# A change to a kernel

A Trainium2 kernel in raw Bass. Each change is traced through the code before it is run; then its result is given, and at the end why.

## The kernel

This version passes the check below. Parts that the changes do not touch are left out, as marked.

~~~python
import concourse.bass as bass
from concourse import mybir
from contextlib import ExitStack
F32 = mybir.dt.float32
F32R = mybir.dt.float32r
I32 = mybir.dt.int32
ALU = mybir.AluOpType
ACT = mybir.ActivationFunctionType
AX = mybir.AxisListType.X
P = 128
L, NB = 4, 512
TOK = L * NB
HID = 1024
KC = HID // P
QT = NB // P
NT = TOK // P
DM, DIN, DST, NH, HD, TAPS = 128, 256, 16, 4, 64, 7
# ... lines 18 to 20 left out
INTER = 3584
NKV = 1601
LAT = 64
KCHUNK = [402, 400, 400, 399]
KSTART = [0, 402, 802, 1202]
CW = 402
CSTART = [0, 402, 804, NKV - CW]
NCH = L * len(CSTART)
CXR = 3
# ... lines 30 to 34 left out
NXC = L * QT * CONV
NSZ = L * QT * DIN
KEYS_AT = 5
CN_STEPS = (6, 7)
NKT = -(-NKV // P)
KPAD = NKT * P
# ... lines 41 to 43 left out
HEADS = 16
# ... lines 45 to 57 left out
def mixer(nc, d, ctxT, wkv_in, wqd_in, wqk_in, wv_in, kvd, cq, ident, shared, x1):
    with ExitStack() as ctx:
        def sb(name, shape, dt=F32):
            return ctx.enter_context(nc.sbuf_tensor(name, shape, dt))
# ... lines 62 to 84 stand in the diff
        wx = sb("a_wx", [P, CONV])
# ... lines 86 to 93 left out
        alog = sb("a_alog", [P, NH])
# ... lines 95 to 100 left out
        g1 = sb("a_g1", [P, 1])
        gates = sb("a_gates", [P, 2])
        u = sb("a_u", [P, TOK])
        xmid = sb("a_xmid", [P, TOK])
# ... lines 105 to 123 left out
        wkv = sb("a_wkv", [P, KC, LAT])
        wqd = sb("a_wqd", [P, KC, P])
        xT = xst[:, 0, :].rearrange("p (j c k) -> p j c k", j=2, c=KC)
        cx = sb("a_cx", [P, CXR, KC, CW])
        kv = sb("a_kv", [P, 2, 2, CW // 2])
# ... lines 129 to 137 left out
        X, (E, U1, R, M) = flat(dt[:, :, :, :]), [flat(sp[:, k, :, :, :]) for k in range(4)]
# ... lines 139 to 141 left out
        CHUNKS = [(l, b) for b in MIXES for l in reversed(range(L))]
# ... lines 143 to 149 stand in the diff
            for dst, src in ((ident, d["ident"]), (wzd, d["wzd"]), (alog, d["alog"].partition_broadcast(P)),
                             (dtb, d["dtb"].partition_broadcast(P)), (g1, d["g1"].partition_broadcast(P)),
                             (wx, d["wx"]), (cw, d["cw"].partition_broadcast(P)), (cb, d["cb"].broadcast_to([2, CONV])),
                             (dres, d["dres"].partition_broadcast(P)), (fcd, d["fcd"])):
                Q.dma_start(dst[:], src).then_inc(small, 16)
            for l in range(2, L):
                Q.dma_start(quarter(l), d["xT"][:, :, l * NB:(l + 1) * NB]).then_inc(xin[l + 1], 16)
            for dst, src in ((nw, d["nw"]), (wo, d["wo"]), (wup, d["wup"]), (bup, d["bup"].partition_broadcast(P))):
                Q.dma_start(dst[:], src).then_inc(small_late, 16)
            Q.wait_ge(s_down, L)
            def residual(t):
# ... lines 161 to 168 stand in the diff
                    for z in range(2):
                        seen = 4 * CW - NKV if j % 4 == 3 and z == 0 else 0
                        k0 = CSTART[j % 4] + z * CW // 2
                        Q.dma_start(kvd[j // 4, :, k0 + seen:k0 + CW // 2],
                                    kv[z * LAT:(z + 1) * LAT, pair % 2, j % 2, seen:CW // 2]).then_inc(s_kvout[pair % 2], 16)
            for j in range(NCH):
                if j >= CXR:
                    Q.wait_ge(s_cmm, j - CXR + 1)
                if j >= 5 and j % 2:
                    store_context((j - 5) // 2)
                Q.dma_start(cx[:, j % CXR, :, :], ctxT[j // 4, :, :, CSTART[j % 4]:CSTART[j % 4] + CW]).then_inc(s_cin[j % CXR], 16)
            for pair in range(NCH // 2 - 2, NCH // 2):
# ... lines 181 to 187 stand in the diff
                Q.dma_start(keys["kv"][z * LAT:(z + 1) * LAT, 0:NKV], kvd[0, :, :]).then_inc(s_kin, 16)
# ... lines 189 to 192 left out
            for r in range(RING):
# ... lines 194 to 204 stand in the diff
                    ins = T.matmul(ps[4 + l][:, :], wd[:, c, :], quarter(l)[:, c, :], start=(c == 0), stop=(c == KC - 1))
                ins.then_inc(s_down, 1)
            T.wait_ge(small, 10 * 16)
            T.wait_ge(s_gelu, 1)
            def gates(i, t):
# ... lines 210 to 249 left out
            def turn(i, n):
                b = OUTS[n]
                for z in range(2):
# ... lines 253 to 258 left out
                    elif z:
                        T.wait_ge(s_cev, 4 * i + 1)
# ... lines 261 to 267 left out
            def project_out(i, n):
                T.wait_ge(s_turned, i * 2 * QT + 2 * n + 2)
# ... lines 270 to 276 stand in the diff
            for i in range(2):
                if i:
                    T.wait_ge(s_u, QT)
                    T.wait_ge(s_cev, 4)
# ... lines 281 to 293 stand in the diff
                    if k + AHEAD < NT:
# ... lines 295 to 342 left out
            def turn_keys(k):
# ... lines 344 to 349 left out
                    for rows, tile in key_tiles(keys["kv"], t):
                        ins = T.matmul(ps[7][rows, at:at + LAT], tile, ident[0:LAT, 0:LAT], start=True, stop=True)
                ins.then_inc(s_cnp, 1)
            for t in range(NT + 4):
# ... lines 354 to 358 left out
                    turn_back(t - 3)
# ... lines 360 to 375 stand in the diff
                    S.wait_ge(s_kvout[pair % 2], 64 * (pair // 2))
                S.copy(kv[:, pair % 2, :, :], ps[PAIR_BANK[pair]][:, 0:CW].rearrange("p (j k) -> p j k", j=2)).then_inc(s_cev, 1)
            for i in range(2):
# ... lines 379 to 384 left out
                    S.activation(xc[:, l, b, :], ps[4 + k % 4][:, 0:CONV], ACT.Silu).then_inc(s_xc, 1)
# ... lines 386 to 397 stand in the diff
                    t = l * QT + b
                    S.wait_ge(s_tr, i * NT + k + 1)
                    S.copy(xst[:, :, t * P:(t + 1) * P],
# ... lines 401 to 504 left out
        def vector():
            n = 0
            def own(ins):
                nonlocal n
                n += 1
# ... lines 510 to 516 stand in the diff
            keep_input(1)
            V.wait_ge(small, 10 * 16)
            V.tensor_single_scalar(alog[:, :], alog[:, :], 85.0, ALU.min).then_inc(s_prep, 1)
# ... lines 520 to 523 left out
            own(V.tensor_tensor(cb[:, :], cb[:, :], cbh[:, :].bitcast(F32), ALU.subtract))
            for j in range(L):
                V.tensor_tensor(wt[:, j, :], wx[:, :], cw[:, L - 1 - j, :], ALU.mult)
            V.wait_ge(s_own, n)
            own(V.tensor_scalar(cb[:, :], cb[:, :], ident[0:2, 1:2], None, ALU.mult))
# ... lines 529 to 537 stand in the diff
            keep_input(3)
            for i in range(2):
                for t in range(NT):
                    l, b = t // QT, t % QT
                    V.wait_ge(s_sz, i * NT + t + 1)
                    V.tensor_tensor(dt[:, l, b, :].rearrange("p (a h) -> p a h", a=2),
                                    ps[t % 4][:, DIN:ZD].rearrange("p (a h) -> p a h", a=2),
                                    dtb[:, :].unsqueeze(1).broadcast_to([P, 2, NH]), ALU.add).then_inc(s_dt, 1)
                if i == 0:
                    V.wait_ge(small_late, 4 * 16)
# ... lines 548 to 557 stand in the diff
                V.wait_ge(s_own, n)
                V.tensor_tensor(U1, U1, M, ALU.add)
                own(V.tensor_tensor(R, R, M, ALU.add))
                V.wait_ge(s_own, n)
                V.reciprocal(U1, U1)
                own(V.tensor_tensor(R, R, E, ALU.mult))
                V.wait_ge(s_own, n)
                V.tensor_tensor(R, R, U1, ALU.mult)
                own(V.tensor_single_scalar(M, X, 0.0, ALU.max))
                V.wait_ge(s_own, n)
                own(V.tensor_tensor(X, M, R, ALU.add))
# ... lines 569 to 577 stand in the diff
                    return da[:, r, :, half * NH:(half + 1) * NH]
# ... lines 579 to 608 left out
                def mix(k, between=()):
                    b = OUTS[k]
                    V.wait_ge(s_diag, i * QT + k + 1)
                    for s in range(L):
                        xs = xc[:, s, b, 0:DIN].rearrange("p (h e) -> p h e", h=NH).unsqueeze(1).broadcast_to([P, L, NH, HD])
                        ws = mm[:, b, :, s, :].unsqueeze(3).broadcast_to([P, L, NH, HD])
                        dst = (y[:, :, b, :] if s == 0 else tmp[:, :, :]).rearrange("p t (h e) -> p t h e", h=NH)
# ... lines 616 to 644 left out
            def project(t):
                nonlocal n
                r = t % RING
                V.wait_ge(s_bup, t + 1)
                V.wait_ge(s_up, t + 1)
                for k in range(2):
                    sl = slice(k * 512, (k + 1) * 512)
                    V.scalar_tensor_tensor(out=xr[:, r, sl], in0=xr[:, r, sl], scalar=2.0, in1=ps[2 * (t % 2) + k][:, :],
                                           op0=ALU.mult, op1=ALU.add).then_inc(s_res, 1)
                for k in range(2):
                    V.wait_ge(s_res, 2 * t + k + 1)
                    own(V.bn_stats(stats[:, r, k, :], xr[:, r, k * 512:(k + 1) * 512]))
                V.wait_ge(s_own, n)
                if t >= RING:
                    V.wait_ge(s_out, t - RING + 1)
                own(V.bn_aggr(mv[:, r, :], stats[:, r, :, :].rearrange("p a b -> p (a b)")))
                V.wait_ge(s_own, n)
                V.tensor_scalar(rstd[:, r:r + 1], mv[:, r, 1:2], 1e-5, None, ALU.add).then_inc(s_var, 1)
            def normalise(t):
# ... lines 664 to 667 left out
                V.tensor_scalar(nmr[:, r:r + 1], mv[:, r, 0:1], rstd[:, r:r + 1], -1.0,
                                ALU.mult, ALU.mult).then_inc(s_nmr, 1)
            for t in range(NT):
                project(t)
                if t:
# ... lines 673 to 683 stand in the diff
                G.wait_ge(xres[t % RING], 16 * (t // RING + 1))
                G.tensor_tensor(xr[:, t % RING, :], xr[:, t % RING, :], bup[:, :], ALU.add).then_inc(s_bup, 1)
# ... lines 686 to 692 left out
NHEAD = L * HEADS
UNITS = QT
NU = NHEAD * UNITS
# ... lines 696 to 699 left out
# ... lines 700 to 710 stand in the diff
LN_VAR, ROOT_PAIR, ROOT_STEPS, LN_PAIR, STORE_PAIR = 31, 17, 3, 20, 23
WEIGH_AT = 6
# ... lines 713 to 718 stand in the diff
def ring_events():
    out = [("project", 0, 0)]
    for k in range(NU + OUT_AT):
        if k % 8 == 5 and k + 3 < NU:
            out.append(("project", (k + 3) // 4, 0))
# ... lines 724 to 732 left out
def attention(nc, d, kvd, cq, ident, shared, raw, wint, x1, x2):
    with ExitStack() as ctx:
        def sb(name, shape, dt=F32):
            return ctx.enter_context(nc.sbuf_tensor(name, shape, dt))
        def sem(name):
            return ctx.enter_context(nc.semaphore("b_" + name))
        T, V, S, G, Q = nc.tensor, nc.vector, nc.scalar, nc.gpsimd, nc.sync
        kin = [sem(f"kin{b}") for b in range(L)]
# ... lines 741 to 747 stand in the diff
        s_tr, s_pe = sem("tr"), sem("pe")
# ... lines 749 to 761 stand in the diff
        qs = [sb(f"b_qs{j}", [P, 2, NB], F32R) for j in range(2)]
        pr = [sb(f"b_pr{j}", [P, KPAD]) for j in range(2)]
        tn = [sb(f"b_tn{j}", [P, 4, 2, SEG]) for j in range(2)]
# ... lines 765 to 770 stand in the diff
# ... lines 771 to 780 left out
        mi = ctx.enter_context(nc.psum_tensor("b_mi", [P, 512], F32))
# ... lines 782 to 788 left out
        def moved(eng, p):
            eng.wait_ge(s_move[p % 2], len(BY_DMA) * 16 * (p // 2 + 1))
            eng.wait_ge(s_block, len(BY_POOL) * (p + 1))
            eng.wait_ge(s_cross, len(BY_SCALAR) * (p + 1))
        def bank_free(eng, ev):
# ... lines 794 to 800 stand in the diff
                    eng.wait_ge(s_cn, 2 * (g - 1) + e + 1)
                else:
                    eng.wait_ge(s_yo, g + 1)
        def sync():
            def exchange(p):
                s = p % 2
                Q.wait_ge(s_tt, 2 * p + 2)
                if p >= MOVES:
                    Q.wait_ge(s_pv, p - MOVES + 1)
                for a, c in BY_DMA:
                    Q.dma_start(pt[p % MOVES][32 * c:32 * c + 32, a, :, :].rearrange("p t e -> p (t e)"),
# ... lines 812 to 827 stand in the diff
# ... lines 828 to 832 left out
            def load_rows(b, q):
# ... lines 834 to 859 stand in the diff
                if b >= 0 and b + 2 < L and QT <= n < 2 * QT:
                    load_rows(b + 2, n - QT)
            def late(early):
# ... lines 863 to 871 left out
        def tensor():
# ... lines 873 to 882 left out
            def project(g):
                ev = ("project", g, 0)
                bank_free(T, ev)
                b, h = g // HEADS, g % HEADS
                T.matmul(mi[:, :], wqk[:, h:h + 2, :].rearrange("p a e -> p (a e)"), cq[:, b * NB:(b + 1) * NB],
                         start=True, stop=True).then_inc(s_q, 1)
# ... lines 889 to 945 left out
            for k in range(NU + OUT_AT):
# ... lines 947 to 960 left out
                if 1 <= k <= NU and special(k):
                    turn(k - 1)
        def scalar():
            for half, (lo, hi, k0, k1) in enumerate(SIDE):
# ... lines 965 to 972 stand in the diff
# ... lines 973 to 1023 left out
        def vector():
# ... lines 1025 to 1028 left out
            def low_keys(half):
                at = (slice(None), slice(*SIDE[half][2:]))
                V.wait_ge(s_kh0, half + 1)
                V.tensor_tensor(kl[0][at], kv[at], kh[0][at].bitcast(F32), ALU.subtract).then_inc(s_kl0, 1)
            def keep_latent(b, k):
                chunk = CN_TURNS[k]
# ... lines 1035 to 1045 stand in the diff
                V.wait_ge(s_sc, 2 * u + 1)
                V.tensor_reduce(nm0[:, u % 2:u % 2 + 1], sc[:, at + SIDE[0][0]:at + SIDE[0][1]], AX, ALU.max,
                                negate=True).then_inc(s_part, 1)
            def maximum(u):
                at, j = half_at(u, 1), slice(u % 2, u % 2 + 1)
# ... lines 1051 to 1108 left out
            def norm_piece(k):
# ... lines 1110 to 1117 left out
                    root_bits()
# ... lines 1119 to 1125 stand in the diff
            ins.then_inc(s_zero, 1)
            first_maximum(0)
# ... lines 1128 to 1135 stand in the diff
                    keep_latent(*CN_AT[k])
                if 1 <= k <= NU:
                    turn(k - 1)
                if k + 1 < NU:
# ... lines 1140 to 1153 left out
        def gpsimd():
            def split_keys(b):
                if b >= 2:
                    G.wait_ge(s_sc, 2 * UNITS * HEADS * (b - 1))
                G.wait_ge(kin[b], 32)
                G.tensor_copy(kh[b % 2][:, 0:NKV], kv[:, 0:NKV]).then_inc(s_kh, 1)
                G.wait_ge(s_kh, b)
                G.tensor_tensor(kl[b % 2][:, 0:NKV], kv[:, 0:NKV], kh[b % 2][:, 0:NKV].bitcast(F32), ALU.subtract).then_inc(s_kl, 1)
            def blocks(p):
# ... lines 1163 to 1165 left out
                    G.wait_ge(s_pv, p - MOVES + 1)
# ... lines 1167 to 1172 stand in the diff
                    G.wait_ge(s_yo, g - 1)
                G.tensor_tensor(rd[:, g % 2, :], den[:, g % 2, :, 0], den[:, g % 2, :, 1], ALU.add).then_inc(s_sm, 1)
            def output(g):
                b, h = g // HEADS, g % HEADS
# ... lines 1177 to 1180 left out
                G.tensor_tensor(yh, yh, yo[:, g % 2, :, :], ALU.add).then_inc(s_ya, 1)
# ... lines 1182 to 1185 left out
            def root_step(b, n):
# ... lines 1187 to 1191 left out
                G.tensor_tensor(step[:, :], step[:, :], var[:, :], ALU.mult).then_inc(s_root, 1)
                G.wait_ge(s_root, done + 2)
                G.tensor_scalar(step[:, :], step[:, :], -0.5, 1.5, ALU.mult, ALU.add).then_inc(s_root, 1)
                G.wait_ge(s_root, done + 3)
                G.tensor_tensor(rstd[:, :], rstd[:, :], step[:, :], ALU.mult).then_inc(s_root, 1)
            def factors(b):
                G.wait_ge(s_root, (4 * ROOT_STEPS + 1) * (b + 1) - 1)
                G.tensor_tensor(step[:, :], mv[:, :, 0], rstd[:, :], ALU.mult).then_inc(s_root, 1)
# ... lines 1200 to 1209 stand in the diff
                if p < PAIRS:
# ... lines 1211 to 1222 left out
                if 1 <= b < L and LN_PAIR <= n < LN_PAIR + QT:
# ... lines 1224 to 1229 stand in the diff
        last_statistics, last_rows = vector()
# ... lines 1231 to 1237 left out
NB2 = HALF // 512
# ... lines 1239 to 1244 stand in the diff
    (0, 3, 1, 0, 3, 1, 0, 2, 1, 0, 1, 2, 0, 2, 0, 0, 2, 0, 0, 2, 0, 0, 2, 0))]
# ... lines 1246 to 1278 left out
def ffn(nc, d, wint, x2, y_out, rest, b):
    with ExitStack() as ctx:
        def sb(name, shape, dt=F32):
            return ctx.enter_context(nc.sbuf_tensor(name, shape, dt))
        def sem(name):
            return ctx.enter_context(nc.semaphore("c_" + name))
        T, V, S, G, Q = nc.tensor, nc.vector, nc.scalar, nc.gpsimd, nc.sync
        s_ident, s_scales = sem("ident"), sem("scales")
        xin, stored = sem("xin"), [sem(f"out{k}") for k in range(OR)]
# ... lines 1288 to 1338 left out
        def sync():
            def load(n, t):
                if t < NT2:
                    if t >= 2:
                        Q.wait_ge(s_p[n], (t - 1) * KC)
                    Q.dma_start(w[n][t % 2][:, :].bitcast(F32), wint[n][t % NI, :, :]).then_inc(s_w[n][t % 2], 16)
# ... lines 1345 to 1362 left out
            def store(f, t):
                Q.wait_ge(s_out, f * HT + t + 1)
# ... lines 1365 to 1379 stand in the diff
                    Q.dma_start(ident[:, :], d["ident"]).then_inc(s_ident, 16)
                    Q.dma_start(sgu[:, :, :], d["gus"]).then_inc(s_scales, 16)
            rest["late"](early)
# ... lines 1383 to 1466 left out
        def scalar():
            def evict(x, t):
# ... lines 1469 to 1471 left out
                if k == 0:
                    if t >= 2:
                        S.wait_ge(s_silu if n == "g" else s_h, t - 1)
                    dst = part[n][t % 2]
                else:
# ... lines 1477 to 1479 left out
                    dst = scaled[m % 2]
# ... lines 1481 to 1487 left out
            def high(t):
# ... lines 1489 to 1640 left out
        def gpsimd():
            def add(x, t):
# ... lines 1643 to 1656 left out
            def low(t):
# ... lines 1658 to 1683 left out
def network(nc, d, out):
    x1 = nc.dram_tensor("x1", [TOK, HID], F32).ap()
    x2 = nc.dram_tensor("x2", [TOK, HID], F32).ap()
    kvd = nc.dram_tensor("kvd", [L, LAT, NKV], F32).ap()
    wint = {n: nc.dram_tensor("wint_" + n, [INTER // P, P, HID], F32).ap() for n in "gud"}
    raw = {n + z: d["c_" + n + z] for n in "gud" for z in "wz"}
    with nc.sbuf_tensor("cq", [P, TOK], F32) as cq, nc.sbuf_tensor("ident", [P, P], F32) as ident, \
            nc.sbuf_tensor("shared", [P, NXC + 2 * NSZ], F32) as shared:
# ... lines 1692 to 1742 left out
~~~

## The check

Each version is built for the chip and then run in the instruction-level simulator with its race detector on. The run must end, and the outputs must be finite and agree with the reference within bounds. A version can fail by a data race, a semaphore race, a deadlock, NaN or inf, wrong values, a read of memory that it has not written, or a refusal by the build. The simulator fills memory that was never written with NaN and refuses most reads of bytes that still belong to an earlier tile.

## Change 1, to the kernel above

~~~diff
--- before.py
+++ after.py
@@ -62,23 +62,23 @@
         def sem(name):
             return ctx.enter_context(nc.semaphore("a_" + name))
         T, V, S, G, Q = nc.tensor, nc.vector, nc.scalar, nc.gpsimd, nc.sync
-        first, small, small_late = sem("first"), sem("small"), sem("small_late")
+        small, small_late = sem("small"), sem("small_late")
         xin = [sem(f"xin{k}") for k in range(L + 1)]
         xres, stored = [sem(f"xres{k}") for k in range(RING)], [sem(f"out{k}") for k in range(RING)]
-        s_down, s_gelu, s_xmid = sem("down"), sem("gelu"), sem("xmid")
-        s_gates, s_prep = sem("gates"), sem("prep")
+        s_down, s_gelu = sem("down"), sem("gelu")
+        s_prep = sem("prep")
         s_z, s_sz, s_dt = sem("z"), sem("sz"), sem("dt")
-        s_soft, s_e1, s_decay_in = sem("softplus_decay"), sem("e1"), sem("decay_in")
+        s_soft, s_soft_in = sem("softplus_decay"), sem("softplus_decay_in")
         s_x, s_xc, s_tr, s_xst, s_fcd = (sem(n) for n in ("x", "xc", "tr", "xst", "fcd"))
         s_own = sem("vector_own")
         s_diag, s_yz = sem("diag"), sem("yz")
         s_sq, s_root, s_rec, s_normed, s_normed_last = sem("sq"), sem("root"), sem("reciprocal"), sem("normed"), sem("normed_last")
         s_turn, s_turned, s_proj, s_u = sem("turn"), sem("turned"), sem("proj"), sem("u")
         s_mix, s_bup, s_up, s_res, s_var, s_std, s_nmr, s_out = (sem(n) for n in ("mix", "bup_in", "up", "res", "var", "std", "nmr", "normalised"))
-        s_wctx, s_cin, s_cmm, s_cev = sem("wkv"), [sem(f"cin{k}") for k in range(CXR)], sem("ctx_mm"), sem("ctx_evicted")
+        s_wts, s_cin, s_cmm, s_cev = sem("attention_weights"), [sem(f"cin{k}") for k in range(CXR)], sem("ctx_mm"), sem("ctx_evicted")
         s_back, s_xT, s_lat, s_cq = (sem(n) for n in ("back", "xT", "latent", "cq"))
         s_kvout = [sem(f"kv_out{k}") for k in range(2)]
-        s_early, s_kin, s_pad, s_cnp, s_cn = (sem(n) for n in ("early", "keys_in", "pad", "cn_ps", "cn"))
+        s_kin, s_pad, s_cnp, s_cn = (sem(n) for n in ("keys_in", "pad", "cn_ps", "cn"))
         wd = sb("a_wd", [P, KC, DM])
         bd = sb("a_bd", [P, 1])
         wzd = sb("a_wzd", [P, ZD])
@@ -143,7 +143,7 @@
         OUTS = MIXES
         def sync():
             for dst, src in ((wd, d["wd"]), (bd, d["bd"])):
-                Q.dma_start(dst[:], src).then_inc(first, 16)
+                Q.dma_start(dst[:], src).then_inc(xin[0], 16)
             for z in range(2):
                 Q.dma_start(quarter(0)[:, 4 * z:4 * z + 4, :], d["xT"][:, 4 * z:4 * z + 4, 0:NB]).then_inc(xin[z], 16)
             Q.dma_start(quarter(1), d["xT"][:, :, NB:2 * NB]).then_inc(xin[2], 16)
@@ -161,8 +161,8 @@
                 Q.dma_start(xr[:, t % RING, :], d["x"][t * P:(t + 1) * P, :]).then_inc(xres[t % RING], 16)
             for t in range(RING):
                 residual(t)
-            Q.dma_start(wkv[:, :, :], wkv_in[:, :, 0:LAT]).then_inc(s_wctx, 16)
-            Q.dma_start(wqd[:, :, :], wqd_in).then_inc(s_wctx, 16)
+            Q.dma_start(wkv[:, :, :], wkv_in[:, :, 0:LAT]).then_inc(s_wts, 16)
+            Q.dma_start(wqd[:, :, :], wqd_in).then_inc(s_wts, 16)
             def store_context(pair):
                 Q.wait_ge(s_cev, pair + 1)
                 for j in (2 * pair, 2 * pair + 1):
@@ -181,7 +181,7 @@
                 store_context(pair)
             Q.wait_ge(s_mix, 1)
             for dst, src in ((keys["wqk"], wqk_in), (keys["wv"], wv_in)):
-                Q.dma_start(dst, src).then_inc(s_early, 16)
+                Q.dma_start(dst, src).then_inc(s_wts, 16)
             for k in range(2):
                 Q.wait_ge(s_kvout[k], 64)
             for z in range(2):
@@ -194,11 +194,10 @@
                 Q.wait_ge(stored[r], NT // RING * 16)
             for k in range(2):
                 Q.wait_ge(s_kvout[k], 4 * 4 * 16)
-            Q.wait_ge(s_early, 32)
+            Q.wait_ge(s_wts, 64)
         def tensor():
-            T.wait_ge(first, 32)
             for l in range(L):
-                T.wait_ge(xin[l + 1 if l else 0], 16)
+                T.wait_ge(xin[l + 1 if l else 0], 16 if l else 48)
                 for c in range(KC):
                     if l == 0 and c == 4:
                         T.wait_ge(xin[1], 16)
@@ -270,7 +269,7 @@
                 if n >= 2:
                     T.wait_ge(s_u, i * QT + n - 1)
                 elif n == 0:
-                    T.wait_ge(s_prep, 3)
+                    T.wait_ge(s_prep, 7)
                 for c in range(2):
                     ins = T.matmul(ps[6 + n % 2][:, :], wo[:, c, :], by_group(xst[:, c, :])[:, :, OUTS[n], :], start=(c == 0), stop=(c == 1))
                 ins.then_inc(s_proj, 1)
@@ -281,13 +280,13 @@
                 for t in range(4):
                     gates(i, t)
                 if i == 0:
-                    T.wait_ge(s_prep, 2)
+                    T.wait_ge(s_prep, 4)
                     T.wait_ge(s_gelu, L)
                 for k in range(AHEAD):
                     convolve(i, k)
                 for t in range(4, NT):
                     gates(i, t)
-                T.wait_ge(s_wctx, 32)
+                T.wait_ge(s_wts, 32)
                 for k in range(NT + 1):
                     if k < NT:
                         channels_first(i, k)
@@ -360,16 +359,15 @@
                 if t >= 4:
                     latent_query(t - 4)
         def scalar():
-            S.wait_ge(first, 32)
             for l in range(L):
                 S.wait_ge(s_down, l + 1)
                 S.activation(u[:, l * NB:(l + 1) * NB], ps[4 + l][:, :], ACT.Gelu, bias=bd[:, :]).then_inc(s_gelu, 1)
                 if l == 1:
                     S.wait_ge(small, 10 * 16)
-                    S.wait_ge(s_prep, 1)
-                    S.activation(alog[:, :], alog[:, :], ACT.Exp).then_inc(s_gates, 1)
-                    S.activation(g1[:, :], g1[:, :], ACT.Sigmoid).then_inc(s_gates, 1)
-            S.wait_ge(s_xmid, L)
+                    S.wait_ge(s_prep, 3)
+                    S.activation(alog[:, :], alog[:, :], ACT.Exp).then_inc(s_soft, 1)
+                    S.activation(g1[:, :], g1[:, :], ACT.Sigmoid).then_inc(s_soft, 1)
+            S.wait_ge(s_prep, 6)
             def keep_context(pair):
                 S.wait_ge(s_cmm, 2 * pair + 2)
                 if pair >= 2:
@@ -386,12 +384,12 @@
                 def softplus_and_decay(between):
                     S.wait_ge(s_dt, (i + 1) * NT)
                     S.activation(E, X, ACT.Abs).then_inc(s_soft, 1)
-                    S.wait_ge(s_soft, 4 * i + 1)
+                    S.wait_ge(s_soft, 4 * i + 3)
                     S.activation(E, E, ACT.Exp, scale=-1.0).then_inc(s_soft, 1)
-                    S.wait_ge(s_e1, i + 1)
+                    S.wait_ge(s_soft_in, 2 * i + 1)
                     S.activation(R, U1, ACT.Ln).then_inc(s_soft, 1)
                     between()
-                    S.wait_ge(s_decay_in, i + 1)
+                    S.wait_ge(s_soft_in, 2 * i + 2)
                     S.activation(flat(da[:, :, :, :]), flat(da[:, :, :, :]), ACT.Exp).then_inc(s_soft, 1)
                 def channels_first(k):
                     l, b = CHUNKS[k]
@@ -510,7 +508,7 @@
                 ins.then_inc(s_own, 1)
             def keep_input(l):
                 V.wait_ge(s_gelu, l + 1)
-                V.tensor_copy(xmid[:, l * NB:(l + 1) * NB], u[:, l * NB:(l + 1) * NB]).then_inc(s_xmid, 1)
+                V.tensor_copy(xmid[:, l * NB:(l + 1) * NB], u[:, l * NB:(l + 1) * NB]).then_inc(s_prep, 1)
             V.memset(eps[:, :], 1e-5)
             own(V.memset(ones[:, :], 1.0))
             keep_input(0)
@@ -529,9 +527,9 @@
             V.wait_ge(s_own, n)
             V.scalar_tensor_tensor(out=cbr[:, :], in0=cbh[:, :].bitcast(F32), scalar=ident[0:2, 0:1], in1=cb[:, :],
                                    op0=ALU.mult, op1=ALU.add).then_inc(s_prep, 1)
-            V.wait_ge(s_gates, 1)
+            V.wait_ge(s_soft, 1)
             V.tensor_scalar(alog[:, :], alog[:, :], -1.0, None, ALU.mult)
-            V.wait_ge(s_gates, 2)
+            V.wait_ge(s_soft, 2)
             V.tensor_scalar(gates[:, 0:1], g1[:, :], 1.0, 1.0, ALU.mult, ALU.add)
             V.tensor_scalar(gates[:, 1:2], g1[:, :], -1.0, 1.0, ALU.mult, ALU.add)
             keep_input(2)
@@ -548,10 +546,10 @@
                     for c in range(2):
                         V.tensor_scalar(wo[:, c, :], wo[:, c, :], nw[:, c:c + 1], None, ALU.mult)
                     V.tensor_scalar(bup[:, :], bup[:, :], 0.5, None, ALU.mult).then_inc(s_prep, 1)
-                V.wait_ge(s_soft, 4 * i + 2)
-                V.tensor_scalar(U1, E, 1.0, None, ALU.add).then_inc(s_e1, 1)
-                V.wait_ge(s_e1, i + 1)
-                V.wait_ge(s_soft, 4 * i + 3)
+                V.wait_ge(s_soft, 4 * i + 4)
+                V.tensor_scalar(U1, E, 1.0, None, ALU.add).then_inc(s_soft_in, 1)
+                V.wait_ge(s_soft_in, 2 * i + 1)
+                V.wait_ge(s_soft, 4 * i + 5)
                 own(V.tensor_scalar(U1, U1, -1.0, None, ALU.add))
                 V.wait_ge(s_own, n)
                 own(V.tensor_single_scalar(M, U1, 0.0, ALU.is_equal))
@@ -569,9 +567,9 @@
                 V.wait_ge(s_own, n)
                 V.tensor_tensor(da[:, :, :, :].rearrange("p l b (a h) -> p (l b a) h", a=2),
                                 dt[:, :, :, :].rearrange("p l b (a h) -> p (l b a) h", a=2),
-                                alog[:, :].unsqueeze(1).broadcast_to([P, L * QT * 2, NH]), ALU.mult).then_inc(s_decay_in, 1)
-                V.wait_ge(s_soft, 4 * i + 4)
-                V.wait_ge(s_decay_in, i + 1)
+                                alog[:, :].unsqueeze(1).broadcast_to([P, L * QT * 2, NH]), ALU.mult).then_inc(s_soft_in, 1)
+                V.wait_ge(s_soft, 4 * i + 6)
+                V.wait_ge(s_soft_in, 2 * i + 2)
                 def step(t, s):
                     return dt[:, s, :, (s > t) * NH:(s > t) * NH + NH]
                 def decay(r, half):
@@ -673,11 +671,11 @@
                     normalise(t - 1)
             normalise(NT - 1)
         def gpsimd():
-            G.wait_ge(s_prep, 3)
+            G.wait_ge(s_prep, 7)
             def first_weights():
                 G.wait_ge(s_mix, 1)
                 G.memset(keys["kv"][:, NKV:KPAD], 0.0).then_inc(s_pad, 1)
-                G.wait_ge(s_early, 32)
+                G.wait_ge(s_wts, 64)
             for t in range(NT):
                 if t == KEYS_AT:
                     first_weights()
@@ -700,11 +698,11 @@
 SCORE = [[(0, 402, 110), (402, 400, 512)], [(798, 402, 110), (1200, 402, 512)]]
 SIDE = [(110, 912, 0, 802), (114, 913, 802, NKV)]
 CN_AT = {28: (1, 0), 36: (1, 1), 76: (2, 0), 84: (2, 1), 140: (3, 0), 148: (3, 1)}
-KEYS_LOAD = {24: 2, 52: 3}
+KEYS_LOAD = {24: (2, 0), 25: (2, 1), 52: (3, 0), 53: (3, 1)}
 NBLK = INTER // P
 BLOCKS = [(n, j) for j in range(NBLK) for n in "gud"]
 PER_BATCH = len(BLOCKS) // L
-FREE = (2, 5, 8, 11, 14, 20, 21, 22, 23, 30, 31)
+FREE = (1, 2, 5, 9, 13, 17, 21, 23, 25, 29, 31)
 LATE = 3 * (PAIRS // L)
 BUSY = [n for n in range(PAIRS // L) if n not in FREE]
 LN_SLOTS = [15, 16, 19, 20, 23, 24, 27, 28]
@@ -713,6 +711,7 @@
 LATENT_AT = 9
 OUT_AT = 11
 MOVES = 3
+RAW = 3
 def block_of(p):
     b, n = p // (PAIRS // L), p % (PAIRS // L)
     return b * PER_BATCH + BUSY.index(n) if n in BUSY else None
@@ -741,7 +740,7 @@
         yin, stored = [sem("yin0"), sem("yin1")], [sem("stored0"), sem("stored1")]
         s_zero, s_kh0, s_kl0, s_kh, s_kl = (sem(n) for n in ("zero", "kh0", "kl0", "kh", "kl"))
         s_cnp, s_cn = sem("cn_ps"), sem("cn")
-        s_q, s_qh, s_ql = sem("q"), sem("qh"), sem("ql")
+        s_q, s_qh, s_ql, s_qf = sem("q"), sem("qh"), sem("ql"), sem("q_kept")
         s_sc, s_nm, s_ex, s_tt = (sem(n) for n in ("scores", "nm", "ex", "turned"))
         s_part = sem("nm_part")
         s_move, s_block, s_cross = [sem("move0"), sem("move1")], sem("block"), sem("cross")
@@ -749,13 +748,17 @@
         s_pv, s_ot, s_sm, s_rd, s_op, s_yo, s_ya = (sem(n) for n in ("pv", "ot", "sm", "rd", "out_ps", "yo", "ya"))
         s_own, s_var, s_std, s_nmr, s_norm, s_norm_act = (sem(n) for n in ("vector_own", "var", "std", "nmr", "norm", "norm_act"))
         s_root = sem("root")
-        s_rin, s_sub, s_cast = [sem("raw0"), sem("raw1")], sem("sub"), sem("cast")
-        s_wout = [sem("wint0"), sem("wint1")]
+        s_rin, s_sub, s_cast = [sem(f"raw{j}") for j in range(RAW)], sem("sub"), sem("cast")
+        s_wout = [sem(f"wint{j}") for j in range(RAW)]
         keys = keys_of(shared)
         wqk, wv, cn, kv = (keys[n] for n in ("wqk", "wv", "cn", "kv"))
+        keys_end = KPAD + 2 * HEADS * LAT + L * NKT * LAT
         y0 = sb("b_y0", [P, QT, HID])
-        rw = [sb(f"b_rw{j}", [P, HID], I32) for j in range(2)]
-        rz = [sb(f"b_rz{j}", [P, HID], I32) for j in range(2)]
+        rw = [sb(f"b_rw{j}", [P, HID], I32) for j in range(RAW - 1)]
+        rz = [sb(f"b_rz{j}", [P, HID], I32) for j in range(RAW - 1)]
+        raw_at = keys_end + NB
+        rw.insert(0, shared[:, raw_at:raw_at + HID].bitcast(I32))
+        rz.insert(0, shared[:, raw_at + HID:raw_at + 2 * HID].bitcast(I32))
         y = [y0, sb("b_y1", [P, QT, HID])]
         kh = [sb(f"b_kh{j}", [P, KPAD], F32R) for j in range(2)]
         kl = [sb(f"b_kl{j}", [P, KPAD], F32R) for j in range(2)]
@@ -765,6 +768,7 @@
         pt = [sb(f"b_pt{j}", [P, 4, 2, SEG]) for j in range(2)]
         pt.append(shared[:, NXC + 2 * NSZ - 8 * SEG:NXC + 2 * NSZ].rearrange("p (a z e) -> p a z e", a=4, z=2))
         pe = [sb(f"b_pe{j}", [P, NKT - NDT, 2, P]) for j in range(3)]
+        qf = shared[:, keys_end:keys_end + NB]
         ot = sb("b_ot", [P, NB])
         yo = sb("b_yo", [P, 2, QT, LAT])
         nm = sb("b_nm", [P, 2])
@@ -794,7 +798,7 @@
             if AT[ev]:
                 kind, g, e = EVENTS[AT[ev] - 1]
                 if kind == "project":
-                    eng.wait_ge(s_ql, g + 2)
+                    eng.wait_ge(s_qf, g // 2) if g else eng.wait_ge(s_ql, 2)
                 elif kind == "turn":
                     eng.wait_ge(s_pe, g + 1)
                 elif kind == "cn":
@@ -812,16 +816,16 @@
                                 tn[s][32 * a:32 * a + 32, c, :, :].rearrange("p t e -> p (t e)")).then_inc(s_move[s], 16)
             def load(i):
                 n, j = BLOCKS[i]
-                if i >= 2:
-                    Q.wait_ge(s_wout[i % 2], 16 * (i // 2))
-                Q.dma_start(rw[i % 2][:, :], raw[n + "w"][j, :, :]).then_inc(s_rin[i % 2], 16)
-                if i >= 2:
-                    Q.wait_ge(s_sub, i - 1)
-                Q.dma_start(rz[i % 2][:, :], raw[n + "z"][j:j + 1, :].broadcast_to([P, HID])).then_inc(s_rin[i % 2], 16)
+                if i >= RAW:
+                    Q.wait_ge(s_wout[i % RAW], 16 * (i // RAW))
+                Q.dma_start(rw[i % RAW][:, :], raw[n + "w"][j, :, :]).then_inc(s_rin[i % RAW], 16)
+                if i >= RAW:
+                    Q.wait_ge(s_sub, i - RAW + 1)
+                Q.dma_start(rz[i % RAW][:, :], raw[n + "z"][j:j + 1, :].broadcast_to([P, HID])).then_inc(s_rin[i % RAW], 16)
             def store(i):
                 n, j = BLOCKS[i]
                 Q.wait_ge(s_cast, i + 1)
-                Q.dma_start(wint[n][j, :, :], rw[i % 2][:, :].bitcast(F32)).then_inc(s_wout[i % 2], 16)
+                Q.dma_start(wint[n][j, :, :], rw[i % RAW][:, :].bitcast(F32)).then_inc(s_wout[i % RAW], 16)
             def store_rows(b, q):
                 if b < L - 1:
                     Q.wait_ge(s_norm, QT * b + q + 1)
@@ -834,26 +838,28 @@
                 if b >= 2:
                     Q.wait_ge(stored[b % 2], 16 * QT * (b // 2))
                 Q.dma_start(y[b % 2][:, q, :], x1_v[b, :, q, :]).then_inc(yin[b % 2], 16)
-            def load_keys(b):
-                for z in range(2):
-                    Q.dma_start(kv[z * LAT:(z + 1) * LAT, 0:NKV], kvd[b, :, :]).then_inc(kin[b], 16)
+            def load_keys(b, z):
+                Q.dma_start(kv[z * LAT:(z + 1) * LAT, 0:NKV], kvd[b, :, :]).then_inc(kin[b], 16)
             Q.wait_ge(s_kl0, 2)
-            load_keys(1)
-            load(0)
+            for z in range(2):
+                load_keys(1, z)
+            for i in range(RAW):
+                load(i)
             for b in range(2):
                 for q in range(QT):
                     load_rows(b, q)
             def pair(p):
+                exchange(p)
+                i = block_of(p - 2) if p >= 2 else None
+                if i is not None and i + RAW < len(BLOCKS):
+                    load(i + RAW)
                 if p and block_of(p - 1) is not None:
                     store(block_of(p - 1))
-                exchange(p)
-                i = block_of(p)
-                if i is not None and i + 1 < len(BLOCKS):
-                    load(i + 1)
                 if p in KEYS_LOAD:
-                    Q.wait_ge(s_kl, KEYS_LOAD[p] - 1)
-                    Q.wait_ge(s_cnp, 2 * (KEYS_LOAD[p] - 1))
-                    load_keys(KEYS_LOAD[p])
+                    b, z = KEYS_LOAD[p]
+                    Q.wait_ge(s_kl, b - 1)
+                    Q.wait_ge(s_cnp, 2 * (b - 1))
+                    load_keys(b, z)
                 b, n = p // (PAIRS // L) - 1, p % (PAIRS // L) - STORE_PAIR
                 if b >= 0 and 0 <= n < QT:
                     store_rows(b, n)
@@ -965,8 +971,12 @@
                 S.copy(kh[0][:, k0:k1], kv[:, k0:k1]).then_inc(s_kh0, 1)
             def project(g):
                 S.wait_ge(s_q, g // 2 + 1)
-                S.copy(qs[g // 2 % 2][0:LAT, 0, :], mi[0:LAT, :]).then_inc(s_qh, 1)
-                S.copy(qs[g // 2 % 2][LAT:P, 1, :], mi[LAT:P, :]).then_inc(s_qh, 1)
+                if g == 0:
+                    S.copy(qs[0][0:LAT, 0, :], mi[0:LAT, :]).then_inc(s_qh, 1)
+                    S.copy(qs[0][LAT:P, 1, :], mi[LAT:P, :]).then_inc(s_qh, 1)
+                else:
+                    S.wait_ge(s_ql, g)
+                    S.copy(qf, mi[:, :]).then_inc(s_qf, 1)
             def exponent(u, half):
                 g, q = u // UNITS, u % UNITS
                 lo, hi, k0, k1 = SIDE[half]
@@ -1035,11 +1045,11 @@
                 V.wait_ge(s_cnp, 2 * (b - 1) + k + 1)
                 V.tensor_copy(cn[:, b, chunk[0]:chunk[-1] + 1, :],
                               mi[:, 0:len(chunk) * LAT].rearrange("p (t e) -> p t e", e=LAT)).then_inc(s_cn, 1)
-            def project(g):
-                q = qs[g // 2 % 2]
-                V.wait_ge(s_qh, g + 1)
+            def project_first():
+                q = qs[0]
+                V.wait_ge(s_qh, 1)
                 V.tensor_tensor(q[LAT:P, 0, :], mi[0:LAT, :], q[0:LAT, 0, :].bitcast(F32), ALU.subtract).then_inc(s_ql, 1)
-                V.wait_ge(s_qh, g + 2)
+                V.wait_ge(s_qh, 2)
                 V.tensor_tensor(q[0:LAT, 1, :], mi[LAT:P, :], q[LAT:P, 1, :].bitcast(F32), ALU.subtract).then_inc(s_ql, 1)
             def first_maximum(u):
                 at = half_at(u, 0)
@@ -1119,7 +1129,7 @@
                 elif n == LN_VAR + 2:
                     root_start()
             low_keys(0)
-            project(0)
+            project_first()
             low_keys(1)
             for t in pr:
                 ins = V.memset(t[:, NKV:KPAD], 0.0)
@@ -1128,8 +1138,6 @@
             for k in range(NU + OUT_AT):
                 if k < NU:
                     maximum(k)
-                if k % 8 == 5 and k + 3 < NU:
-                    project((k + 3) // 4)
                 if k % 4 == OUT_AT % 4 and k >= OUT_AT:
                     output((k - OUT_AT) // 4)
                 if k in CN_AT:
@@ -1167,6 +1175,14 @@
                 for n, (a, c) in enumerate(BY_POOL):
                     G.tensor_copy(pt[p % MOVES][32 * c:32 * c + 32, a, :, :], tn[s][32 * a:32 * a + 32, c, :, :]).then_inc(s_block, 1)
                     G.wait_ge(s_block, len(BY_POOL) * p + n + 1)
+            def split_queries(g):
+                q = qs[g // 2 % 2]
+                G.wait_ge(s_qf, g // 2)
+                for z, (high, low) in enumerate(((slice(0, LAT), slice(LAT, P)), (slice(LAT, P), slice(0, LAT)))):
+                    G.tensor_copy(q[high, z, :], qf[high, :]).then_inc(s_qh, 1)
+                    G.wait_ge(s_qh, g + z + 1)
+                    G.tensor_tensor(q[low, z, :], qf[high, :], q[high, z, :].bitcast(F32), ALU.subtract).then_inc(s_ql, 1)
+                    G.wait_ge(s_ql, g + z + 1)
             def sums(g):
                 G.wait_ge(s_ex, (g + 1) * UNITS * 2)
                 if g >= 2:
@@ -1200,10 +1216,10 @@
                 G.wait_ge(s_root, (4 * ROOT_STEPS + 1) * (b + 1))
                 G.tensor_scalar(nmr[:, :], step[:, :], -1.0, None, ALU.mult).then_inc(s_nmr, 1)
             def prepare(i):
-                G.wait_ge(s_rin[i % 2], 32 * (i // 2 + 1))
-                G.tensor_tensor(rw[i % 2][:, :], rw[i % 2][:, :], rz[i % 2][:, :], ALU.subtract).then_inc(s_sub, 1)
+                G.wait_ge(s_rin[i % RAW], 32 * (i // RAW + 1))
+                G.tensor_tensor(rw[i % RAW][:, :], rw[i % RAW][:, :], rz[i % RAW][:, :], ALU.subtract).then_inc(s_sub, 1)
                 G.wait_ge(s_sub, i + 1)
-                G.tensor_copy(rw[i % 2][:, :].bitcast(F32R), rw[i % 2][:, :]).then_inc(s_cast, 1)
+                G.tensor_copy(rw[i % RAW][:, :].bitcast(F32R), rw[i % RAW][:, :]).then_inc(s_cast, 1)
             G.wait_ge(s_zero, 2)
             split_keys(1)
             for p in range(PAIRS + 4):
@@ -1224,6 +1240,8 @@
                     normalise(b - 1, n - LN_PAIR)
                 if n == 2 and 1 <= b <= 2:
                     split_keys(b + 1)
+                if p % 4 == 1 and 2 * p + 6 < NU:
+                    split_queries((p + 3) // 2)
         late, last_stores = sync()
         tensor()
         last_std, last_rows_act = scalar()
@@ -1239,6 +1257,7 @@
 XR = 8
 OR = 4
 FIRST = [("u", 0), ("g", 0)]
+FIRST_PAIR = 29
 SECOND = [("u", 1), ("g", 1), ("d", 0), ("d", 1)]
 STEPS = [(x, lag) for x, lag in zip(
     "u0 d6 g4 u1 d7 g5 u2 d0 g6 u3 g7 d1 g0 d2 u4 g1 d3 u5 g2 d4 u6 g3 d5 u7".split(),
@@ -1365,15 +1384,16 @@
                 Q.dma_start(out_v[f, t], xs[:, t % OR + (0 if f else OR), :]).then_inc(stored[t % OR], 16)
             def early(p):
                 n = p - LATE
-                if 2 <= n < 2 + len(FIRST):
-                    load(*FIRST[n - 2])
+                if FIRST_PAIR <= n < FIRST_PAIR + len(FIRST):
+                    Q.wait_ge(b['wout'][0], 16 * len(BLOCKS) // RAW)
+                    load(*FIRST[n - FIRST_PAIR])
                 if n >= PAIRS // L - QT:
                     Q.wait_ge(b['stored'][0], 16 * QT * 2)
                     Q.wait_ge(b['stored'][1], 16 * QT)
                     load_rows(0, n - (PAIRS // L - QT))
                 if p == PAIRS - 1:
-                    for k in range(2):
-                        Q.wait_ge(b['wout'][k], 16 * len(BLOCKS) // 2)
+                    for k in range(RAW):
+                        Q.wait_ge(b['wout'][k], 16 * len(BLOCKS) // RAW)
                     for t in range(QT, HT):
                         load_rows(0, t)
                     Q.wait_ge(b['q'], NHEAD // 2)
~~~

### Trace

1. Hunks in order.
 - Mixer semaphores: `first` becomes `xin[0]`; `s_xmid` goes into `s_prep`; `s_gates` into `s_soft`; `s_e1` and `s_decay_in` become `s_soft_in`; `s_wctx` and `s_early` become `s_wts`. Waits are renumbered in sync, tensor, scalar, vector and gpsimd.
 - Constants: `KEYS_LOAD` is split into halves, `FREE` changes, `RAW = 3`.
 - Attention: new `s_qf`; `s_rin`/`s_wout` of three; `rw[0]`, `rz[0]` and `qf` lie in `shared`; `bank_free` waits on `s_qf`.
 - Sync: `load`/`store` modulo 3, `load_keys(b, z)`, new order in `pair`.
 - Queries after the first: scalar copies `mi` to `qf`, gpsimd splits into `qs`; the vector engine keeps only `project_first`.
 - FFN: `FIRST_PAIR = 29`, a wait on `wout[0]`, three final waits.

2. `xin[0]`: wd, bd and the first half quarter each add 16, total 48. Tensor waits 48 for l=0, which needs all three. Does scalar read `bd` unguarded with its wait removed? It waits `s_down` 1, incremented by a matmul after the 48. Ordered.

3. `s_prep` in vector order: keep_input(0)=1, (1)=2, min=3, cbr=4, keep_input(2)=5, (3)=6, bup=7. The old numbering min=1, cbr=2, bup=3 shows that the left-out vector lines add none. Waits: scalar 3 (min), tensor 4 (cbr), scalar 6 (all xmid), tensor and gpsimd 7 (bup). Could scalar's wait for 3 close a cycle? Vector needs `s_gelu` 2 for keep_input(1), and scalar issued that Gelu before the wait. For 6, vector needs `s_soft` 2 and `s_gelu` 4, all issued before. No cycle.

4. `s_soft`: Exp(alog)=1, Sigmoid=2; i=0: Abs 3, Exp 4, Ln 5, decay 6; i=1: 7, 8, 9, 10. Waits 4i+3, 4i+4, 4i+5, 4i+6 give 3..6 and 7..10. `s_soft_in`: U1 is 2i+1, da is 2i+2; waits match (1,2,3,4). Every increment of each is by one engine.

5. `s_wts`: wkv and wqd give 32, wqk and wv give 64. Could the later two meet the wait for 32 while an earlier one is in flight? Sync issues them after `s_mix` 1. The mix needs the chunks that tensor makes after `T.wait_ge(s_wts, 32)`, so the first two have landed by then. Gpsimd's and the final wait for 64 need all four.

6. Space in `shared`: NKT=13, KPAD=1664; `keys_end` = 1664 + 2048 + 3328 = 7040. `qf` is 7040..7552, `rw[0]` 7552..8576, `rz[0]` 8576..9600. CONV is not printed; with DIN + 2·DST = 288, NXC is 4608 and the end 12800. `pt[2]` takes the last 8·SEG; SEG is 32 per transposed tile, at most 12 tiles since `pe` holds NKT-NDT, so it starts at 9728 or later. No overlap. The layout in `keys_of` is left out, but `keys_end` counts kv, the two weights and cn. The allocated tensors remain two rw and two rz, so SBUF does not grow.

7. Block slots. FREE has 11 entries, so BUSY has 21 = 84/4: 0,3,4,6,7,8,10,11,12,14,15,16,18,19,20,22,24,26,27,28,30. Block 0 (p=0): store at pair 1, and at pair 2 `load(3)` waits `s_wout[0]` 16 and `s_sub` 1; both concern block 0, whose store is already issued. Middle: block 9 (n=14) loads at block 6's p + 2 = 12. Last: block 83 is at n=30; its load follows block 80 (n=26) at n=28. The smallest distance between blocks i-3 and i is 4 (6 to 10, 26 to 30), so each load is issued at least two pairs before its use. `s_rin` reaches 32·(i//3+1), and a slot's next load is issued only after its store. `prepare`'s wait is exact.

8. Does the new order in `pair` block? `exchange(p)` needs `s_tt` 2p+2 and `s_pv` p-2, neither of which needs block p-1's store. The last store is in pair 127, since block 83 is at p=126. `early(127)` waits 448 on all three; 84·16//3 = 448, and each slot has 28 stores. Should `early(127)` be called before `pair(127)`, this would hang. That call order in `late` is left out, so no fault can be stated from it.

9. Keys: z=0 at pair 24, z=1 at 25, each after `s_kl` 1 and `s_cnp` 2; `split_keys(2)` runs at p=34 with `kin[2]` at 32. For b=3: pairs 52 and 53, `s_kl` 2 set at p=34, `s_cnp` 4 from units 76 and 84 (pair 42). `split_keys(3)` is at p=66. Closed.

10. Queries. Tensor projects g at k=4g-3 into `mi`; gpsimd at p=(k-3)/2 splits it. First trip: p=1, g=2, wait `s_qf` 1. Copy: `s_qh` 3, subtract: `s_ql` 3, then 4 and 4. Middle p=57, g=30: `s_qf` 15, final counts 32. Last p=121, g=62: counts 64. The copies by scalar/vector for g=0 gave 2 each, and scalar's `s_ql` wait of g orders gpsimd's first increment after them.

11. Can `qf` be overwritten while gpsimd reads it? Scalar waits `s_ql` g, the final subtract of g-2, before writing g. Can `qs` be rewritten while tensor reads it? For g, slot users are groups g-4 and g-3, ending at unit 4g-9. The projection at k=4g-3 is later on the same engine; the Trainium skill's "TensorE: Matmul & The Clock Gate" states matmuls complete in program order, so `s_q`, then `s_qf`, cover it. `mi` is released by `s_qf` g//2 (2→1), or `s_ql` 2 for g=0.

12. Legality: scalar reads PSUM `mi` and writes SBUF; gpsimd touches only `qf` and `qs`, both SBUF, as the Trainium skill's "PSUM — Partial Sum Buffer" requires. The subtract reads both inputs at one start partition and writes the other half. On the two halves, the output low half is not read by gpsimd, and `s_qh` is awaited before the high half is read. Values match the old arithmetic for z=0 and z=1.

13. Does gpsimd's wait for the projection close a cycle? At p it needs tensor's iteration 2p+3. The out-projection before it in `mi` at 2p+1 serves group (p-5)/2, whose pairs end at p-4. Tensor needs the split only for unit 2p+6, which comes later. The exact tensor loop is left out, but the printed numbers leave a margin.

14. FFN prefetch at p=125: block 81 is at n=27, stored at n=28, so the 448 on `wout[0]` is reachable and covers `rw[0]` and `rz[0]`. Should the weight tile cover `qf` too, an exchange of group 62's units has already been awaited; their turn waits for gpsimd's blocks of pair 122, which followed the split at p=121.

15. Weighing: every count agrees. The riskiest new access is scalar's rewrite of `qf`, closed by `S.wait_ge(s_ql, g)`. The remaining doubt is the unprinted call order in `late` and any unprinted wait on a renumbered semaphore. The forecast is a pass.

Verdict before the run: it passes the check (chance of passing: 83 in 100).

### Result

The version passed the check. It also gave the right result on a Trainium2 chip.

## Why change 1 passed

A near version failed with a data race:

~~~text
RaceCondition: Single-core race (core 0)
READ(shared) without proper synchronization with prior op WRITE(c_gw_int0) that updates c_w_g0 to 16, but this READ only waited on c_w_g0 >= 0. The prior op is SDMA packets on HWDGE queue of SP (qSPDynamicHW) engines 0,1,2,3,4,5,6,7,8,9,10,11,12,13,14,15 (#1220 on engine 0).
Prior Instruction I-19862 :  SP DMACopy out=[dt.float32@c_gw_int0_set:[[1024, 128], [1, 1024]]] in=[dt.float32@wint_g_set:[[1024, 128], [1, 1024]]] queue=qSPDynamicHW mode=Copy oob_is_err=True cce_op=AluOpType.bypass single_packet=False ant_dge_precooked=True  update:S[c_w_g0]+=16
[cut]
~~~

From that version to this one (the hunks that bear on the fault; 17 others are left out):

~~~diff
--- before.py
+++ after.py
@@ -760,6 +758,6 @@
         rz = [sb(f"b_rz{j}", [P, HID], I32) for j in range(RAW - 1)]
         raw_at = keys_end + NB
-        rw.append(shared[:, raw_at:raw_at + HID].bitcast(I32))
-        rz.append(shared[:, raw_at + HID:raw_at + 2 * HID].bitcast(I32))
+        rw.insert(0, shared[:, raw_at:raw_at + HID].bitcast(I32))
+        rz.insert(0, shared[:, raw_at + HID:raw_at + 2 * HID].bitcast(I32))
         y = [y0, sb("b_y1", [P, QT, HID])]
         kh = [sb(f"b_kh{j}", [P, KPAD], F32R) for j in range(2)]
@@ -1260,4 +1258,5 @@
 OR = 4
 FIRST = [("u", 0), ("g", 0)]
+FIRST_PAIR = 29
 SECOND = [("u", 1), ("g", 1), ("d", 0), ("d", 1)]
 STEPS = [(x, lag) for x, lag in zip(
@@ -1386,6 +1385,7 @@
             def early(p):
                 n = p - LATE
-                if 2 <= n < 2 + len(FIRST):
-                    load(*FIRST[n - 2])
+                if FIRST_PAIR <= n < FIRST_PAIR + len(FIRST):
+                    Q.wait_ge(b['wout'][0], 16 * len(BLOCKS) // RAW)
+                    load(*FIRST[n - FIRST_PAIR])
                 if n >= PAIRS // L - QT:
                     Q.wait_ge(b['stored'][0], 16 * QT * 2)
~~~

The fragile place is the reuse of `shared`. Attention keeps `qf`, `rw[0]` and `rz[0]` there, and the feed-forward prefetch `load(*FIRST[...])` writes its first weights into a tile, `c_gw_int0` for `("g", 0)`, that by the message above shares memory with `shared`.

The near version issued that prefetch when `2 <= n < 2 + len(FIRST)`, so `("g", 0)` went out at pair 96 + 3 = 99. Its message names the write of `c_gw_int0` and a later READ of `shared` that waited only on `c_w_g0 >= 0`. The message does not name the reader. It is likely a read of the raw-block slot or of `qf`, both in use long after pair 99.

Three edits close it, as the code shows. `rw.insert(0, ...)` and `rz.insert(0, ...)` make the shared slot number 0, whose last block is 81 at n = 27, stored at n = 28. `FIRST_PAIR = 29` moves the prefetch to pairs 125 and 126. `Q.wait_ge(b['wout'][0], 16 * len(BLOCKS) // RAW)` waits for 448, all 28 stores of that slot; each store follows the cast, which follows the subtract that reads `rz[0]`. As slot 2, its last block 83 would be stored only at n = 31. The last `split_queries` is at pair 121, before the prefetch.

The rule, from the message: a read must be ordered with the DMA write, in this kernel by a wait.

The trace in hindsight. The forecast was right. Step 14 decided it: the wait for 448 on `wout[0]` covers `rw[0]` and `rz[0]`, with block 81 stored at n = 28; step 7's table of block slots supports it.

The trace did not say why the shared slot was made number 0.

Step 6 rested on a guessed SEG and on the left-out `keys_of`, step 8 on the left-out call order in `late`, step 13 on the left-out tensor loop, and step 14 on the unseen place of the weight tile. The pass settles the doubt of step 8, since a hang there would have stopped the run, and shows no race on `qf` or the raw slot. The chip gave the right result too.

To carry over. When a buffer moves into memory that a later phase prefetches into, find the last user of each slot placed there and check that the prefetch waits for that user's completion, with the slot numbering and the issue point chosen so that the count is reachable.
